# A change to a kernel

A Trainium2 kernel in raw Bass. Each change is traced through the code before it is run; then its result is given, and at the end why.

## The inputs

From the reference program:

~~~python
kernel_name = 'mk_seq_preln_d1_jaxref_r2_9c740d'
~~~

The reference program's inputs, by name, type and shape:

~~~text
L0_attn_x: float32 [8, 1024, 512]
L0_attn_W_DQ: float32 [512, 128]
L0_attn_W_UQ: float32 [128, 512]
L0_attn_W_QR: float32 [128, 256]
L0_attn_W_DKV: float32 [512, 128]
L0_attn_W_UK: float32 [128, 512]
L0_attn_W_UV: float32 [128, 512]
L0_attn_W_KR: float32 [512, 16]
L0_attn_W_O: float32 [512, 512]
L0_ffn_w_gate: float32 [1408, 512]
L0_ffn_w_up: float32 [1408, 512]
L0_ffn_w_down: float32 [512, 1408]
~~~

## The kernel

This version passes the check below. Parts that the changes do not touch are left out, as marked.

~~~python
from contextlib import ExitStack
import numpy as np
import concourse.bass as bass
from concourse import mybir
F32 = mybir.dt.float32
F32R = mybir.dt.float32r
I32 = mybir.dt.int32
U8 = mybir.dt.uint8
ALU = mybir.AluOpType
ACT = mybir.ActivationFunctionType
AX_X = mybir.AxisListType.X
P = 128
BANK = 512
S = 1024
D = 512
HEADS, DH, DR = 16, 32, 16
LAT = 128
DC = D // P
NI = 4
GROUPS = HEADS // NI
# ... lines 21 to 25 left out
SCALE = 1.0 / float(np.sqrt(np.float32(DH + DR)))
P_MAX = float(np.exp(CLIP * SCALE))
P_MIN = float(np.exp(-CLIP * SCALE))
def rope_tables():
    inv = np.power(np.float32(10000.0), -np.arange(0, DR, 2, dtype=np.float32) / np.float32(DR)).astype(np.float32)
    ang = np.arange(S, dtype=np.float32)[:, None] * inv
    cos, sin = np.cos(ang).T, np.sin(ang).T
    reps = P // (DR // 2)
    turn = np.tile(np.concatenate([-sin, sin]), (P // DR, 1))
    planes = [np.tile(-sin, (reps, 1)), np.tile(cos, (reps, 1)), np.tile(sin, (reps, 1)), turn]
    return np.ascontiguousarray(np.stack(planes).astype(np.float32))
def own(eng, sem, count):
    eng.wait_ge(sem, count)
# ... lines 39 to 43 left out
SCALES_STEPS, ROUND_STEPS = 4, 3
# ... lines 45 to 48 left out
def fp4_scales(dve, x, amax, scale, inv, sem, base):
    dve.tensor_reduce(amax, blocks_of(x), AX_X, ALU.max, apply_absolute_value=True).then_inc(sem, 1)
    own(dve, sem, base + 1)
    dve.tensor_scalar(scale, amax, SIXTH * MAGIC, MIN_SCALE * MAGIC, ALU.mult, ALU.max).then_inc(sem, 1)
    own(dve, sem, base + 2)
    dve.reciprocal(inv, scale).then_inc(sem, 1)
    own(dve, sem, base + 3)
    dve.tensor_scalar(inv, inv, TIES, None, ALU.mult).then_inc(sem, 1)
CODE_ZERO = 64.0
CODE_STEP = float(2 ** 23)
CODES = 4
CONSTANT_BYTES = float(np.frombuffer(bytes([64] * CODES), np.float32)[0])
def fp4_half_scales(dve, x, amax, scale, inv, sem, base):
    dve.tensor_reduce(amax, blocks_of(x), AX_X, ALU.max, apply_absolute_value=True).then_inc(sem, 1)
    own(dve, sem, base + 1)
    dve.tensor_scalar(scale, amax, SIXTH / 2, MIN_SCALE / 2, ALU.mult, ALU.max).then_inc(sem, 1)
    own(dve, sem, base + 2)
    dve.reciprocal(inv, scale).then_inc(sem, 1)
    own(dve, sem, base + 3)
    dve.tensor_scalar(inv, inv, TIES / CODE_STEP, None, ALU.mult).then_inc(sem, 1)
def fp4_round(dve, y, big, tmp, sem, base):
    bits = big.bitcast(I32)
    dve.tensor_scalar(bits, bits, EXPONENT, TOP_MANTISSA, ALU.bitwise_and, ALU.bitwise_or).then_inc(sem, 1)
    own(dve, sem, base + 1)
    dve.scalar_tensor_tensor(out=tmp, in0=big, scalar=1.5, in1=y, op0=ALU.max, op1=ALU.add).then_inc(sem, 1)
    own(dve, sem, base + 2)
    dve.scalar_tensor_tensor(out=y, in0=big, scalar=1.5, in1=tmp, op0=ALU.max, op1=ALU.subtract,
# ... lines 76 to 83 left out
class Front:
    def __init__(self, nc, ctx, t):
        def sb(name, shape, dt=F32):
            return ctx.enter_context(nc.sbuf_tensor("sb_" + name, shape, dt, side="right"))
        def sem(name):
            return ctx.enter_context(nc.semaphore(name))
        self.kq_raw = sb("kq_raw", [P, 2, S])
        self.qr = sb("qr0", [P, S], F32R)
        self.kr_hi, self.kr_lo = (sb(f"kr_{x}0", [P, S], F32R) for x in ("hi", "lo"))
        self.v = sb("v0", [P, S // P, P])
# ... lines 94 to 98 left out
        self.piece_amax, self.piece_scale, self.piece_inv = (sb(f"piece_{x}", [P, WP // QB])
                                                             for x in ("amax", "scale", "inv"))
        self.bound = sb("bound", [P, P])
        self.ones = sb("ones", [P, DH])
        self.s_cst = sem("cst")
        self.raw_loaded = sem("raw_loaded")
        self.loaded = [sem(f"group_loaded{s}") for s in range(2)]
# ... lines 106 to 112 stand in the diff
        for s in range(2):
            for c in range(2):
                sp.dma_start(self.rq_v[s, c, b, :, :, cols], self.r_out[:, half, s, c]).then_inc(self.stored[half], 16)
# ... lines 116 to 120 left out
        sp.dma_start(self.t["wq_all"][n], self.piece_y[:]).then_inc(self.piece_stored, 16)
    def load_raw(self, sp, g):
        for k in range(2):
# ... lines 124 to 133 stand in the diff
    def load_values(self, sp, g, done, v):
        sp.dma_start(v[:], self.t["v"][g].rearrange("(k p) d -> p k d", p=P)).then_inc(done, 16)
def projections(nc, t, B, front):
    with ExitStack() as ctx:
        def sb(name, shape, dt=F32):
            return ctx.enter_context(nc.sbuf_tensor("sb_" + name, shape, dt))
        def sem(name):
            return ctx.enter_context(nc.semaphore(name))
# ... lines 142 to 148 left out
        kr_raw = sb("kr_raw", [P, DC, DR])
# ... lines 150 to 154 left out
        moments = sb("moments", [P, 4, 2])
        vareps = sb("vareps", [P, 4])
        negmean = sb("negmean", [P, 4])
        rstd = sb("rstd", [P, 4])
        shift = sb("shift", [P, 4])
# ... lines 160 to 164 left out
        rope = sb("rope", [P, 4, S])
        turned_kr = sb("turned_kr", [DR, 2, BANK])
# ... lines 167 to 183 left out
        s_rstd = sem("rstd_done")
# ... lines 185 to 202 left out
        kq_v = t["kq"].rearrange("k (b m i) p t -> k b (i p) m t", m=GROUPS, i=NI)
# ... lines 204 to 231 left out
        def _(sp):
# ... lines 233 to 266 left out
            def body(n, b, half, last):
# ... lines 268 to 273 left out
                for s in range(2):
                    for copy in range(2):
                        sp.dma_start(t["kr"][s, b * 2 + copy, :, cols],
                                     kr_out[0:DR, half, s, :]).then_inc(stored[half], 16)
# ... lines 278 to 296 left out
        def _(pool):
            pool.memset(mhalf[:], -0.5).then_inc(s_rstd, 1)
            pool.sem_inc(rope_lo, 2)
            pool.wait_ge(s_rstd, 1)
            def inverse_deviation(m):
# ... lines 302 to 304 left out
                pool.tensor_tensor(rstd[:], vareps[:], mhalf[:], ALU.pow).then_inc(s_rstd, 1)
                own(pool, s_rstd, m * 2 + 2)
                pool.tensor_tensor(shift[:], negmean[:], rstd[:], ALU.mult).then_inc(s_rstd, 1)
# ... lines 308 to 314 left out
            def body(n, b, half, last):
                for k, name in enumerate(("KR", "R")):
# ... lines 317 to 325 left out
                    pool.tensor_tensor(lo, a, hi, ALU.subtract).then_inc(rope_lo, 1)
# ... lines 327 to 330 left out
        def _(act):
            def normalise(m, u):
                act.wait_ge(s_rstd, m * 2 + 3)
                for s in range(2):
                    j = 2 * u + s
                    i = act.activation(xhat[:, u, s, :], xin[:, u, s, :], ACT.Identity, bias=shift[:, j:j + 1],
                                       scale=rstd[:, j:j + 1])
                i.then_inc(xin_free, 1)
# ... lines 339 to 342 left out
            def round_x(u, number, ring_slot):
                act.wait_ge(ps_ready, number + 1)
                src = ring[ring_slot][:].rearrange("p s (c q) -> p s c q", c=DC)
                dst = xt_hi[:, :, u * 256:(u + 1) * 256].rearrange("p c (s q) -> p s c q", s=2)
                for s in range(2):
                    i = act.copy(dst[:, s], src[:, s])
                i.then_inc(act_hi, 1)
# ... lines 350 to 356 left out
            def body(n, b, half, last):
                units = units_of(last)
                act.wait_ge(stored[half], b * STORES1 + STORES1)
                for name in units:
# ... lines 361 to 379 left out
                    if name == ("R" if last else "K1"):
                        act.wait_ge(rope_sum, n * 2 + 1)
                        act.copy(kr_out[0:DR, half, 0, :].bitcast(F32R), turned_kr[:, 0, :]).then_inc(rope_hi, 1)
# ... lines 383 to 387 left out
        def _(dve):
# ... lines 389 to 392 left out
            def row_stats(m):
# ... lines 394 to 399 left out
                for j in range(4):
                    dve.bn_aggr(moments[:, j, :], stats[:, j, :]).then_inc(s_stat, 1)
                own(dve, s_stat, m * 10 + 8)
                if not (isinstance(m, int) and m == 0):
                    dve.wait_ge(s_rstd, m * 2 + 1)
                dve.tensor_scalar(negmean[:], moments[:, :, 0], -1.0, None, ALU.mult).then_inc(s_stat, 1)
                dve.tensor_scalar(vareps[:], moments[:, :, 1], LN_EPS, None, ALU.add).then_inc(s_stat, 1)
            def rest_of_x(u, where, hi_count, free_count):
                dve.wait_ge(act_hi, hi_count)
                src = ring[where][:].rearrange("p s (c q) -> p s c q", c=DC)
                dst = xt_lo[:, :, u * 256:(u + 1) * 256].rearrange("p c (s q) -> p s c q", s=2)
                hi = xt_hi[:, :, u * 256:(u + 1) * 256].rearrange("p c (s q) -> p s c q", s=2)
                for s in range(2):
                    i = dve.tensor_tensor(dst[:, s], src[:, s], hi[:, s].bitcast(F32), ALU.subtract)
                i.then_inc(dve_free, 1)
                if u == 1:
                    own(dve, dve_free, free_count)
                    dve.sem_inc(xt_done, 1)
            row_stats(0)
            dve.wait_ge(s_whi, 1)
            dve.tensor_tensor(w_lo[:, 0:O_KR], w_raw[:, 0:O_KR], w_hi[:, 0:O_KR].bitcast(F32),
                              ALU.subtract).then_inc(s_wlo, 1)
# ... lines 422 to 425 left out
            for parity in range(2):
                dve.tensor_copy(krw[:, :, 8 * parity:8 * parity + 8], kr_raw[:, :, parity:DR:2]).then_inc(s_kr, 1)
                dve.tensor_copy(krw[:, :, 40 - 8 * parity:48 - 8 * parity], kr_raw[:, :, parity:DR:2]).then_inc(s_kr, 1)
# ... lines 429 to 433 left out
            dve.tensor_tensor(w_lo[:, O_KR:NW], w_raw[:, O_KR:NW], w_hi[:, O_KR:NW].bitcast(F32),
                              ALU.subtract).then_inc(s_wlo, 1)
# ... lines 436 to 438 left out
            def quantise_first(n):
# ... lines 440 to 444 left out
                dve.tensor_tensor(y, blocks_of(piece_in[:]), spread(piece_inv[:], WP // QB),
                                  ALU.mult).then_inc(piece_ready, 1)
            def quantise_rest(n):
                own(dve, piece_ready, n + 1)
                dve.tensor_scalar(piece_big[:], piece_y[:], MAGIC, None, ALU.mult).then_inc(piece_magic, 1)
# ... lines 450 to 452 left out
                dve.tensor_tensor(y, y, spread(piece_scale[:], WP // QB), ALU.mult).then_inc(piece_done, 1)
            def body(n, b, half, last):
                units = units_of(last)
                his = [u for u in HI1 if u in units]
                for name in units:
# ... lines 458 to 461 left out
                    if name[0] == "C":
                        k = int(name[1])
                        dve.wait_ge(act_hi, hi_count)
                        dve.tensor_tensor(c_lo[:, k], ps[:, 0], c_hi[:, k].bitcast(F32),
                                          ALU.subtract).then_inc(dve_free, 1)
                    elif name == "KR":
# ... lines 468 to 470 left out
                        dve.tensor_tensor(turned_kr[:, 0, :], ps[0:DR, 0, :], rope[0:DR, 1, pos], ALU.mult)
                        dve.tensor_tensor(turned_kr[:, 1, :], ps[32:32 + DR, 0, :], rope[32:32 + DR, 3, pos],
                                          ALU.mult).then_inc(dve_free, 1)
                    elif name == "R":
# ... lines 475 to 477 left out
                        dve.tensor_tensor(turned[:, 0], ps[:, 0, :].unsqueeze(1).to_broadcast([P, 2, BANK]),
                                          rope[:, 1:3, pos], ALU.mult)
                        dve.tensor_tensor(turned[:, 1], ps[:, 1, :].unsqueeze(1).to_broadcast([P, 2, BANK]),
                                          rope[:, 0:2, pos], ALU.mult).then_inc(dve_free, 1)
                        if not last:
                            quantise_rest(n)
                    elif name[0] == "X":
                        rest_of_x(int(name[1]), slot(units, name), hi_count,
# ... lines 486 to 553 left out
            blocks(pe, body)
RING2 = 3
PROBS = 6
# ... lines 557 to 563 stand in the diff
TOTAL = "total"
DENOMS = [0, 1, 2, 3, 8, 9, 10, 11, TOTAL]
DENOMS_AT = {3: [0], 4: [1], 5: [2], 6: [3], 9: [8], 11: [9]}
# ... lines 567 to 576 left out
CHUNK = 2 * NI * S // P
class Ahead:
    def __init__(self, nc, ctx, t):
        def sb(name, shape, dt=F32):
            return ctx.enter_context(nc.sbuf_tensor("sb_" + name, shape, dt))
        def sem(name):
            return ctx.enter_context(nc.semaphore(name))
        self.ident = sb("ident3", [P, P])
        self.x1 = sb("x1", [P, 4, D])
# ... lines 586 to 611 left out
        self.inv_v = t["dinv"].rearrange("a p c -> (a p c)").rearrange("(b g i j q) -> b j i g q", g=GROUPS, i=NI, q=P,
# ... lines 613 to 621 left out
    def load_x(self, sp, b, j):
        i = j % 2
        b, j = (b + 1, j - TILES) if j >= TILES else (b, j)
        sp.dma_start(self.x1[:, j % 4, :], self.x_v[b, j]).then_inc(self.x_loaded[i], 16)
    def load_inverse(self, sp, b, j):
        b, j = (b + 1, j - TILES) if j >= TILES else (b, j)
        for i in range(NI):
            sp.dma_start(self.inv_in[i * DH:(i + 1) * DH],
                         self.inv_v[b, j, i].unsqueeze(0).to_broadcast([DH, GROUPS, P])).then_inc(self.inv_loaded, 16)
    def divide_tile(self, pool, i, inverses, loads):
# ... lines 632 to 634 left out
        pool.tensor_tensor(at, at, self.inv_in[:], ALU.mult).then_inc(self.at_divided, 1)
# ... lines 636 to 644 left out
def attention(nc, t, B, front, ahead):
    with ExitStack() as ctx:
        def sb(name, shape, dt=F32):
            return ctx.enter_context(nc.sbuf_tensor("sb_" + name, shape, dt))
        def sem(name):
            return ctx.enter_context(nc.semaphore(name))
# ... lines 651 to 653 left out
        split0 = [sb(f"{x}0", [P, S], F32R) for x in ("k_hi", "k_lo", "q_hi", "q_lo")]
        split1 = [sb(f"{x}1", [P, S], F32R) for x in ("k_hi", "k_lo", "q_hi", "q_lo")]
        low_probs = sb("probs", [P, PROBS - 2, NI, BANK])
# ... lines 657 to 659 left out
        qr = [front.qr, sb("qr1", [P, S], F32R)]
        kr_hi = [front.kr_hi, sb("kr_hi1", [P, S], F32R)]
        kr_lo = [front.kr_lo, sb("kr_lo1", [P, S], F32R)]
        v_sb = [front.v, sb("v1", [P, S // P, P])]
# ... lines 664 to 679 left out
        loaded = front.loaded
# ... lines 681 to 692 left out
        dn_v = t["dn"].rearrange("a p c -> (a p c)").rearrange("(g i q) -> g i q", i=NI, q=S)
# ... lines 694 to 706 left out
        def following(it2, s):
# ... lines 708 to 722 left out
        def _(sp):
            def load_raw(it2, s):
                g = it2 * 2 + s
                sp.wait_ge(raw_split, g * 2 + 2)
# ... lines 727 to 736 stand in the diff
                sp.wait_ge(w_done, it2 + 1)
                sp.dma_start(t["wq_all"][2 * B + it2], w_sb[:]).then_inc(w_stored, 16)
            def store(it2, s, half):
# ... lines 740 to 743 left out
                sp.dma_start(dn_v[it2 * 2 + s, :, half * BANK:(half + 1) * BANK],
                             d_sb[0:P:DH, :]).then_inc(d_stored[half], 16)
# ... lines 746 to 753 left out
            def body(it2, s, first, last):
                if not first:
                    store(*preceding(it2, s), 1)
                    if not last:
                        sp.wait_ge(pv_done, step_no(it2, s, 0) + PROBS)
                        load(*following(it2, s))
# ... lines 760 to 766 left out
                if last:
                    sp.dma_start(ahead.ident[:], t["ident"]).then_inc(ahead.s_id, 16)
                    sp.dma_start(ahead.x1[:], t["W_O"].rearrange("(c p) n -> p c n", p=P)).then_inc(ahead.s_wo, 16)
# ... lines 770 to 796 left out
        def _(pool):
            ahead.divide_tile(pool, 0, 16 * NI, 16)
        @block.scalar
        def _(act):
# ... lines 801 to 811 left out
            def exponentials(it2, s, k, first, between=None):
                number = step_no(it2, s, k)
                off = STEPS[k][2]
                if first and PROBS - 2 <= k < PROBS:
# ... lines 816 to 819 left out
                if k < PROBS and k - PROBS + NS in DENOMS and not first:
                    act.wait_ge(denoms_done, denom_no(*preceding(it2, s), DENOMS.index(k - PROBS + NS) + 1))
                for n, x in enumerate(SUMS):
                    if k - PROBS in x:
                        act.wait_ge(summed, sums(it2, s, n + 1))
                    if k - PROBS + NS in x and not first:
                        act.wait_ge(summed, sums(*preceding(it2, s), n + 1))
                for pair in range(2):
                    act.wait_ge(sc_ready, number * 2 + (pair + 1))
                    act.activation(probs(k)[:, 2 * pair:2 * pair + 2, off:BANK],
                                   scores[(2 * k + pair) % RING2][:, :, off:BANK], ACT.Exp,
                                   scale=SCALE).then_inc(sc_free, 1)
# ... lines 832 to 844 left out
            def body(it2, s, first, last):
                for k in range(NS):
# ... lines 847 to 864 left out
                    if last and 7 <= k < 7 + GROUPS:
                        if k == 7:
                            act.wait_ge(ahead.s_wo, 16)
                        act.copy(ahead.wo_hi[:, k - 7], ahead.x1[:, k - 7]).then_inc(ahead.s_wo_hi, 1)
# ... lines 869 to 873 left out
        def _(dve):
# ... lines 875 to 903 left out
            def rest_of_raw(it2, s, k):
                dve.wait_ge(raw_rounded, it2 * 4 + (s * 2 + k + 1))
                dve.tensor_tensor((k_lo, q_lo)[k][s][:], kq_raw[:, k], (k_hi, q_hi)[k][s][:].bitcast(F32),
                                  ALU.subtract).then_inc(raw_split, 1)
# ... lines 908 to 911 left out
            def rest_of_wo(c):
                dve.wait_ge(ahead.s_wo_hi, c + 1)
                dve.tensor_tensor(ahead.wo_lo[:, c], ahead.x1[:, c], ahead.wo_hi[:, c].bitcast(F32),
                                  ALU.subtract).then_inc(ahead.s_wo_lo, 1)
            def body(it2, s, first, last):
# ... lines 917 to 920 left out
                for k in range(NS):
# ... lines 922 to 948 left out
                    elif k == 10 and s == 1:
                        add_sums(it2, s, 1)
                        own(dve, w_rounded, rounded + 2)
                        dve.scalar_tensor_tensor(out=w_sb[:], in0=w_big[:], scalar=1.5, in1=w_tmp[:], op0=ALU.max,
                                                 op1=ALU.subtract, reverse1=True).then_inc(w_rounded, 1)
                    elif k == 3:
# ... lines 955 to 957 left out
                        dve.tensor_scalar(w_inv[:], w_inv[:], TIES, None, ALU.mult).then_inc(w_scaled, 1)
# ... lines 959 to 976 left out
                    elif k == 11 and s == 0:
# ... lines 978 to 981 left out
                        dve.tensor_tensor(w, blocks_of(w_in[:]), spread(w_inv[:], WP // QB), ALU.mult).then_inc(w_y, 1)
                    elif k == 11:
                        own(dve, w_rounded, rounded + 3)
                        dve.tensor_tensor(w, w, spread(w_scale[:], WP // QB), ALU.mult).then_inc(w_done, 1)
# ... lines 986 to 989 left out
        def _(pe):
            pe.sem_inc(pv_done, PROBS)
            pe.wait_ge(s_cst, 3)
            for n in range(WARM_UP):
                pe.matmul(ps_d[0:DH, 0:DH], ones[:], bound[:, 0:DH], start=True, stop=True)
            def score(it2, s, k):
                number = step_no(it2, s, k)
                half, j, off = STEPS[k]
                if k == 0:
                    pe.wait_ge(loaded[s], it2 * LOADS2 + LOADS2)
# ... lines 1000 to 1002 left out
                rounds = [(k_hi, q_hi), (k_lo, q_hi), (k_hi, q_lo), (kr_hi, qr), (kr_lo, qr)]
                pe.wait_ge(sc_free, number * 2 + 2)
                for n, (key, query) in enumerate(rounds):
                    for i in range(NI):
                        rows = slice(DH * i, DH * i + DH)
# ... lines 1008 to 1011 left out
            def weigh(it2, s, k):
# ... lines 1013 to 1018 left out
                for i in range(NI):
                    rows = slice(DH * i, DH * i + DH)
# ... lines 1021 to 1023 left out
            def denominators(it2, s, k):
# ... lines 1025 to 1035 left out
                for i in range(NI):
                    mm = pe.matmul(ps_d[DH * i:DH * i + DH, off:BANK], ones[:], src[:, i, off:BANK], start=start,
# ... lines 1038 to 1040 left out
            def body(it2, s, first, last):
                for k in range(NS):
                    if k + 1 < NS:
                        score(it2, s, k + 1)
                    elif not last:
                        score(*following(it2, s), 0)
                    if k > 0:
                        weigh(it2, s, k - 1)
                    elif not first:
# ... lines 1050 to 1064 left out
TILES = S // P
UNROLL3 = 4
PREP_SLOTS = 7
# ... lines 1068 to 1074 stand in the diff
            return ctx.enter_context(nc.sbuf_tensor("sb_" + name, shape, dt))
        def sem(name):
            return ctx.enter_context(nc.semaphore(name))
        ring = [ctx.enter_context(nc.psum_tensor(f"p3_ring{i}", [P, 2, BANK], F32)) for i in range(RING3 - 1)]
        ring.append(ahead.ps_od)
        ident, x1, at_in, stage = ahead.ident, ahead.x1, ahead.at_in, ahead.stage
# ... lines 1081 to 1084 left out
        tiles = B * S // P
        bodies = tiles // UNROLL3
        xq = sb("xq", [P, D])
        x_big = sb("x_big", [P, D])
        xt_hi, xt_lo = (sb(f"xq_{x}", [P, DC, P], F32R) for x in ("hi", "lo"))
        last_o, last_d = xq, x_big
# ... lines 1091 to 1104 left out
        code_zero = sb("code_zero", [P, 1])
        ht_hi, ht_lo = (sb(f"ht_{x}", [P, FC, P], F32R) for x in ("hi", "lo"))
        stats = sb("stats3", [P, 6])
# ... lines 1108 to 1113 stand in the diff
        all_denoms = B * GROUPS * len(DENOMS)
        h_inv = sb("h_inv", [P, F // QB])
        h_scale = sb("h_scale", [P, 3 * (P // CODES)])
# ... lines 1117 to 1119 left out
        last_stored = sem("last_stored")
        ps_ready = sem("p3_ps_ready")
        ps_free = sem("p3_ps_free")
        ln_steps = sem("ln_steps")
        stats_seen = sem("stats_seen")
# ... lines 1125 to 1130 stand in the diff
        h_scaled = sem("h_scaled")
        h_y = sem("h_y")
        h_magic = sem("h_magic")
        h_round = sem("h_round")
# ... lines 1135 to 1137 left out
        constants = sem("ffn_constants")
# ... lines 1139 to 1150 left out
        def exists(q, r):
            return not isinstance(q, int) or 0 <= q * UNROLL3 + r < tiles
# ... lines 1153 to 1165 left out
        def count(q, r, each, plus=0):
            return q * (UNROLL3 * each) + (r * each + plus)
# ... lines 1168 to 1182 left out
        last_dn = t["dn"].rearrange("a p c -> (a p c)").rearrange("(g i q) -> g i q", i=NI, q=S)[B * GROUPS - 1, :, BANK:S]
# ... lines 1184 to 1206 left out
        def _(sp):
            def store(b, j):
# ... lines 1209 to 1212 left out
                sp.dma_start(out_v[b, j], x1[:, r % 4, :]).then_inc(stored[r % 4], 16)
            def by_blocks(sc):
                return sc.rearrange("c (a r) -> a c r", r=P // CODES)
            def store_x_scale(q, r):
                sp.wait_ge(x_turned_done, count(q, r, 1, 1))
                sp.dma_start(by_blocks(x_sc), x_turned[:]).then_inc(x_scale_stored, 16)
            def spread_x_scale(q, r):
                sp.wait_ge(x_scale_stored, count(q, r, 16, 16))
                sp.dma_start(x_spread[:], x_sc.unsqueeze(1).to_broadcast([P // CODES, CODES, P])
                             ).then_inc(x_spread_loaded, 16)
            def spread_h_scale(q, r, s):
                sp.wait_ge(h_turned_done, count(q, r, 3, s + 1))
                sp.dma_start(by_blocks(h_sc[s]), h_turned[:, s]).then_inc(h_scale_stored, 16)
                sp.wait_ge(h_scale_stored, count(q, r, 48, 16 * s + 16))
                if s < 2:
                    sp.dma_start(h_spread[s], h_sc[s].unsqueeze(1).to_broadcast([P // CODES, CODES, P])
                                 ).then_inc(h_spread_loaded[0], 16)
                else:
                    for c in range(3):
                        blocks = h_sc[s, c * P // QB:(c + 1) * P // QB]
                        sp.dma_start(h_spread[s][:, c, :], blocks.unsqueeze(1).to_broadcast([P // QB, QB, P])
                                     ).then_inc(h_spread_loaded[1], 16)
            sp.wait_ge(ahead.s_wo_lo, GROUPS)
            ahead.load_x(sp, 0, 0)
            for n in range(PREP_SLOTS, len(jobs)):
                earlier = [m for m in range(n) if slot_of(m) == slot_of(n)]
# ... lines 1239 to 1247 stand in the diff
                    sp.dma_start(t["at"][B * GROUPS - 1, :, BANK:S], last_o[:]).then_inc(last_stored, 16)
                    sp.wait_ge(d_copied, 1)
                    sp.dma_start(last_dn, last_d[0:P:DH, :]).then_inc(last_stored, 16)
            sp.wait_ge(ps_free, number(0, -1, "WO") + RING3 + 1)
            sp.wait_ge(last_stored, 32)
# ... lines 1253 to 1257 left out
            def body(b, j):
                q, r = b * HALF + j // UNROLL3, j % UNROLL3
                if exists(q, r + 2):
                    sp.wait_ge(stored[(r + 2) % 4], count(q, (r + 2) // 4 * 4, 4, 16))
                    ahead.load_x(sp, b, j + 2)
# ... lines 1263 to 1276 stand in the diff
                    sp.wait_ge(ahead.chunk_inverted, 2 * B)
                    ahead.store_chunk(sp, 2 * B - 1)
# ... lines 1279 to 1290 left out
            for i in range(4):
                sp.wait_ge(stored[i], 16 * (bodies + 1))
# ... lines 1293 to 1299 stand in the diff
                pool.sem_inc(stored[i], 16)
            def divide(q, r):
                ahead.divide_tile(pool, r % 2, count(q, r, 16 * NI, 16 * NI), count(q, r // 2 * 2, 8, 16))
            def rest_of_attention(q, r):
# ... lines 1304 to 1311 stand in the diff
                pool.wait_ge(h_scaled, count(q, r, 3 * SCALES_STEPS, (s + 1) * SCALES_STEPS))
                pool.tensor_tensor(x, x, spread(h_inv[:, a // QB:b // QB], (b - a) // QB), ALU.mult).then_inc(h_y, 1)
            def rest_of_x(q, r):
                pool.wait_ge(x_hi, count(q, r, 1, 1))
                pool.tensor_tensor(xt_lo[:], x_values, xt_hi[:].bitcast(F32), ALU.subtract).then_inc(x_rest, 1)
            def rest_of_hidden(q, r, j):
                a, b = HT_CHUNKS[j]
                pool.wait_ge(ht_rounded, count(q, r, 2, j + 1))
                pool.tensor_tensor(ht_lo[:, a:b], values(j), ht_hi[:, a:b].bitcast(F32), ALU.subtract).then_inc(ht_rest, 1)
            divide(0, 1)
            inverse_deviation(0, 0)
            rest_of_attention(0, 1)
            rest_of_x(0, 0)
# ... lines 1325 to 1346 stand in the diff
        @block.scalar
        def _(act):
            def round_attention(q, r):
                act.wait_ge(ahead.at_divided, count(q, r, 1, 1))
# ... lines 1351 to 1358 stand in the diff
            def magic_h(q, r, s):
                a, b = SLICES[s]
                act.wait_ge(h_y, count(q, r, 3, s + 1))
                if not (flags(q, r)[0] and s < 2):
                    act.wait_ge(h_round, count(q, r, 3 * ROUND_STEPS, (s - 1) * ROUND_STEPS))
                act.mul(h_big[:, h_slot(r, s), 0:b - a], h[:, a:b], MAGIC).then_inc(h_magic, 1)
# ... lines 1365 to 1368 left out
            def code_x(q, r):
                act.wait_ge(x_chain, count(q, r, X_STEPS, X_STEPS))
                act.activation(x_codes[:].bitcast(U8), xq[:], ACT.Identity, bias=code_zero[:],
                               scale=CODE_STEP).then_inc(x_coded, 1)
            def code_hidden(q, r, s):
                a, b = SLICES[s]
                act.wait_ge(h_round, count(q, r, 3 * ROUND_STEPS, (s + 1) * ROUND_STEPS))
                if s < 2:
                    out, codes = h_codes[s].bitcast(U8), h[:, a:b]
                else:
                    out = bytes_of(h_codes[s])[:, 0:(b - a) // P]
                    codes = h[:, a:b].rearrange("p (c q) -> p c q", q=P)
                act.activation(out, codes, ACT.Identity, bias=code_zero[:], scale=CODE_STEP).then_inc(h_coded, 1)
            def round_x(q, r, it):
                act.wait_ge(ps_free, number(*it, "XT") + RING3 + 1)
                act.copy(xt_hi[:], x_values).then_inc(x_hi, 1)
            def round_hidden(q, r, j):
                a, b = HT_CHUNKS[j]
                act.wait_ge(ps_free, number(q, r, f"HT{j}") + RING3 + 1)
                act.copy(ht_hi[:, a:b], values(j)).then_inc(ht_rounded, 1)
# ... lines 1389 to 1395 stand in the diff
            for n in range(GATE_JOBS):
                round_job(n)
                if n == 0:
                    act.copy(last_o[:], ring[3][:, 0]).then_inc(o_copied, 1)
# ... lines 1400 to 1418 stand in the diff
                        round_job(n)
# ... lines 1420 to 1445 stand in the diff
                round_hidden(bodies - 1, UNROLL3, j)
        @block.vector
        def _(dve):
# ... lines 1449 to 1452 left out
            def residual(q, r, it):
                ps = read_out(*it, "WO")
                dve.wait_ge(ahead.x_loaded[r % 2], count(q, r // 2 * 2, 8, 16))
                x = x1[:, r % 4, :]
                dve.tensor_tensor(x, ps[:, 0, :], x, ALU.add).then_inc(ps_free, 1)
                own(dve, ps_free, number(*it, "WO") + RING3 + 1)
                dve.bn_stats(stats[:], x).then_inc(ln_steps, 1)
                own(dve, ln_steps, count(q, r, 3, 1))
                dve.sem_inc(stats_seen, 1)
                dve.bn_aggr(moments[:], stats[:]).then_inc(ln_steps, 1)
                own(dve, ln_steps, count(q, r, 3, 2))
# ... lines 1464 to 1480 stand in the diff
                return dve.scalar_tensor_tensor(out=out, in0=bytes_of(words)[:, 0:out.shape[1]],
                                                scalar=CODE_ZERO, in1=scales, op0=ALU.subtract, op1=ALU.mult)
            def shared(scales):
                return scales.unsqueeze(1).to_broadcast([P, CODES, P])
            def decode_x(q, r, it):
                dve.wait_ge(x_spread_loaded, count(q, r, 16, 16))
                words = read_out(*it, "XT")[:, 0, 0:P]
                decode(x_values, words, shared(x_spread[:])).then_inc(ps_free, 1)
            def hidden(q, r, s):
                a, b = SLICES[s]
                ps = ring[where(q, r, f"G{s}")]
                dve.wait_ge(silu_done, count(q, r, 3, s + 1))
                dve.tensor_tensor(h[:, a:b], ps[:, 1, 0:b - a], h[:, a:b], ALU.mult).then_inc(ps_free, 1)
                own(dve, ps_free, number(q, r, f"G{s}") + RING3 + 1)
                n = slice(a // QB, b // QB)
                fp4_half_scales(dve, h[:, a:b], amax[:, 0:(b - a) // QB], h_scale[:, n], h_inv[:, n], h_scaled,
                                count(q, r, 3 * SCALES_STEPS, s * SCALES_STEPS))
                dve.transpose(h_turned[:, s], h_scale[:, s * P // CODES:(s + 1) * P // CODES]).then_inc(h_turned_done, 1)
            def round_hidden(q, r, s):
                a, b = SLICES[s]
                dve.wait_ge(h_magic, count(q, r, 3, s + 1))
                fp4_round(dve, h[:, a:b], h_big[:, h_slot(r, s), 0:b - a], h[:, a:b], h_round,
                          count(q, r, 3 * ROUND_STEPS, s * ROUND_STEPS))
            def decode_hidden(q, r, j):
                dve.wait_ge(h_spread_loaded[j], count(q, r - 1, (32, 48)[j], (32, 48)[j]))
                ps = read_out(q, r, f"HT{j}")
                if j == 0:
                    for s in range(2):
                        i = decode(h_values[:, CODES * s:CODES * s + CODES], ps[:, 0, s * P:s * P + P],
                                   shared(h_spread[s]))
                else:
                    i = decode(rest_q, ps[:, 0, 0:P], h_spread[2])
                i.then_inc(ps_free, 1)
            def result(q, r):
                ps = read_out(q, r + 1, "DN")
                x = x1[:, r % 4, :]
                dve.tensor_tensor(x, ps[:, 0, :], x, ALU.add).then_inc(ps_free, 1)
            def rest_of_job(n):
# ... lines 1519 to 1536 stand in the diff
                first = flags(q, r)[0]
                if following:
                    residual(q, r + 1, (q, r))
                if exists(q, r - 1):
                    decode_hidden(q, r, 0)
                if first:
                    for n in range(GATE_JOBS, 24):
                        rest_of_job(n)
                if following:
                    x_to_y(q, r + 1)
# ... lines 1547 to 1569 stand in the diff
                if first:
                    dve.wait_ge(ahead.chunk_loaded, 16 * 2 * B)
                    ahead.invert_chunk(dve)
            iterations(dve, body)
            for j in range(2):
                decode_hidden(bodies - 1, UNROLL3, j)
            result(bodies - 1, 3)
        @block.tensor
        def _(pe):
# ... lines 1579 to 1582 left out
            def project(q, r, it):
                ps = start(*it, "WO")
                pe.wait_ge(at_rest, count(q, r, 1, 1))
# ... lines 1586 to 1591 left out
            def gate_up(q, r, s):
                a0, b0 = SLICES[s]
                ps = start(q, r, f"G{s}")
                if s == 0:
                    pe.wait_ge(x_rest, count(q, r, 1, 1))
# ... lines 1597 to 1608 left out
            def turn_x(q, r, it):
                ps = start(*it, "XT")
                pe.wait_ge(x_coded, count(q, r, 1, 1))
                pe.transpose(ps[:, 0, 0:P], x_codes[:], ident[:]).then_inc(ps_ready, 1)
            def turn_hidden(q, r, j):
                ps = start(q, r, f"HT{j}")
                pe.wait_ge(h_coded, count(q, r - 1, 3, 2 + j))
# ... lines 1616 to 1618 left out
            def down(q, r):
                ps = start(q, r + 1, "DN")
                pe.wait_ge(ht_rest, count(q, r, 2, 2))
# ... lines 1622 to 1640 left out
            pe.wait_ge(ahead.s_id, 16)
            pe.wait_ge(ahead.s_wo_lo, GROUPS)
            for n in range(GATE_JOBS):
# ... lines 1644 to 1650 stand in the diff
                following = exists(q, r + 1)
                if following:
                    project(q, r + 1, (q, r))
                for s in range(3):
                    if s < 2 and exists(q, r - 1):
                        turn_hidden(q, r, s)
                    gate_up(q, r, s)
                if following:
                    turn_x(q, r + 1, (q, r))
                if exists(q, r - 1):
# ... lines 1661 to 1665 left out
def latent_attention_block(nc, x, w_dq, w_uq, w_qr, w_dkv, w_uk, w_uv, w_kr, w_o, w_all, ident, rope, out):
    B = x.shape[0]
    def scratch(name, shape):
# ... lines 1669 to 1675 stand in the diff
             h_sc=scratch("h_sc", (3, P // CODES, P)), wq_all=scratch("wq_all", w_all.shape))
    with ExitStack() as ctx:
        with ExitStack() as front_ctx:
# ... lines 1679 to 1704 left out
~~~

## The check

Each version is built for the chip and then run in the instruction-level simulator with its race detector on. The run must end, and the outputs must be finite and agree with the reference within bounds. A version can fail by a data race, a semaphore race, a deadlock, NaN or inf, wrong values, a read of memory that it has not written, or a refusal by the build. The simulator fills memory that was never written with NaN and refuses most reads of bytes that still belong to an earlier tile. The race detector takes semaphore waits and drains, with what follows from them, as order. Queue order serves between TensorE's matmuls and transposes, except in the row-tile case below; on another engine it does not order a compute instruction's write after an earlier compute instruction's read, whatever the distance. It also counts as data races, when nothing orders them, two engines on one PSUM bank and 32-partition quadrant, reads included; two matmuls from different row tiles of one tiling mode into one bank and quadrant; and two Pool instructions in which different Q7 cores both read or both write the same 16 partitions, the cores being counted from each operand's start partition. A wait on an engine's compute instruction covers its earlier compute instructions. Most reads of SBUF or PSUM bytes last written under another tensor's name are refused, padding included.

## Change 1, to the kernel above

~~~diff
--- before.py
+++ after.py
@@ -106,7 +106,7 @@
         self.stored = [sem(f"stored{h}") for h in range(2)]
         self.piece_stored = sem("piece_stored")
         self.t = t
-        self.rq_v = t["rq"].rearrange("s (b h) (c f) t -> s c b h f t", h=HEADS, c=2)
+        self.rq_v = t["rq"].rearrange("(b h) s (c f) t -> s c b h f t", h=HEADS, c=2)
         self.v_v = t["v"].rearrange("(b g) (t p) d -> b t p g d", g=GROUPS, p=P)
     def store_rope(self, sp, b, half):
         cols = slice(half * BANK, (half + 1) * BANK)
@@ -124,10 +124,8 @@
             sp.dma_start(self.kq_raw[:, k], self.t["kq"][k, bass.ds(g * NI, NI)].rearrange("i p t -> (i p) t")
                          ).then_inc(self.raw_loaded, 16)
     def load_queries(self, sp, g, done, qr):
-        for i in range(NI):
-            for hl in range(2):
-                sp.dma_start(qr[DH * i + DR * hl:DH * i + DR * hl + DR].bitcast(F32),
-                             self.t["rq"][hl, g * NI + i]).then_inc(done, 16)
+        sp.dma_start(qr[:].bitcast(F32), self.t["rq"][bass.ds(g * NI, NI)].rearrange("i s f t -> (i s f) t")
+                     ).then_inc(done, 16)
     def load_key(self, sp, hl, it2, done, kr):
         sp.dma_start(kr[:].bitcast(F32), self.t["kr"][hl, it2].unsqueeze(0).to_broadcast([P // DR, DR, S])
                      ).then_inc(done, 16)
@@ -557,7 +555,7 @@
 HALF = S // BANK
 STEPS = [(half, j, max(0, P * (j - 4 * half))) for half in range(HALF) for j in range(4 * half + 4)]
 NS = len(STEPS)
-LOADS2 = 11 * 16
+LOADS2 = 4 * 16
 SUMS = [(4, 5), (6, 7)]
 TOTAL_STEP = NS - 1
 WARM_UP = 32
@@ -727,10 +725,10 @@
                 front.load_raw(sp, g)
             def load(it2, s):
                 g = it2 * 2 + s
-                front.load_queries(sp, g, loaded[s], qr[s])
                 for hl, kr in enumerate((kr_hi, kr_lo)):
                     front.load_key(sp, hl, it2, loaded[s], kr[s])
                 front.load_values(sp, g, loaded[s], v_sb[s])
+                front.load_queries(sp, g, loaded[s], qr[s])
             def load_piece(it2):
                 sp.dma_start(w_in[:], t["w_all"][2 * B + it2]).then_inc(w_loaded, 16)
             def store_piece(it2):
@@ -1068,7 +1066,7 @@
 GATE_JOBS = 2 * FC
 SLICES = [(0, 512), (512, 1024), (1024, F)]
 HT_CHUNKS = [(0, 8), (8, FC)]
-X_STEPS = 1 + SCALES_STEPS + 1 + ROUND_STEPS
+X_STEPS = SCALES_STEPS + 1 + ROUND_STEPS
 def feed_forward(nc, t, B, ahead):
     with ExitStack() as ctx:
         def sb(name, shape, dt=F32):
@@ -1108,6 +1106,9 @@
         moments = sb("moments3", [P, 2])
         vareps = sb("vareps3", [P, 1])
         rstd = sb("rstd3", [P, 1])
+        shift = sb("shift3", [P, 1])
+        negmean = sb("negmean3", [P, 1])
+        minus = sb("minus_one", [P, 1])
         mhalf = sb("mhalf3", [P, 1])
         amax, x_scale, x_inv = (sb(f"x_{n}", [P, D // QB]) for n in ("amax", "scale", "inv"))
         all_weighed = PROBS + B * GROUPS * NS
@@ -1125,6 +1126,7 @@
         result_seen = sem("result_seen")
         s_rstd = sem("rstd3_done")
         x_chain = sem("x_chain")
+        x_normed = sem("x_normed")
         x_magic = sem("x_magic")
         x_hi = sem("x_hi")
         silu_done = sem("silu_done")
@@ -1239,9 +1241,9 @@
                 if earlier:
                     sp.wait_ge(turned, earlier[-1] + 1)
                 ahead.load_job(sp, n, slot(n))
-                if n == 15:
+                if n == 18:
                     store_x_scale(0, 0)
-                if n == 18:
+                if n == 20:
                     spread_x_scale(0, 0)
                 if n == 11:
                     sp.wait_ge(o_copied, 1)
@@ -1263,14 +1265,15 @@
                 if exists(q, r + 3):
                     sp.wait_ge(ps_free, number(q, r, "WO") + RING3 + 1)
                     ahead.load_tile(sp, b, j + 3)
+                if exists(q, r + 1):
+                    store_x_scale(q, r + 1)
+                    spread_x_scale(q, r + 1)
+                for s in range(2):
+                    spread_h_scale(q, r, s)
                 if exists(q, r + 3):
                     sp.wait_ge(ahead.at_divided, count(q, r, 1, 3))
                     ahead.load_inverse(sp, b, j + 3)
-                if exists(q, r + 1):
-                    store_x_scale(q, r + 1)
-                    spread_x_scale(q, r + 1)
-                for s in range(3):
-                    spread_h_scale(q, r, s)
+                spread_h_scale(q, r, 2)
                 if exists(q, r - 1):
                     store(b, j - 1)
                 if isinstance(b, int) and (b, j) == (0, 1):
@@ -1293,7 +1296,9 @@
         @block.gpsimd
         def _(pool):
             pool.memset(mhalf[:], -0.5).then_inc(s_rstd, 1)
+            pool.memset(minus[:], -1.0).then_inc(constants, 1)
             pool.wait_ge(s_rstd, 1)
+            pool.wait_ge(constants, 1)
             pool.memset(code_zero[:], CODE_ZERO).then_inc(constants, 1)
             pool.memset(h_scale[:, F // QB:], 1.0).then_inc(constants, 1)
             for i in range(4):
@@ -1304,8 +1309,12 @@
                 pool.wait_ge(at_rounded, count(q, r, 1, 1))
                 pool.tensor_tensor(at_lo[:], at_in[:, r % 2], at_hi[:].bitcast(F32), ALU.subtract).then_inc(at_rest, 1)
             def inverse_deviation(q, r):
+                pool.wait_ge(ln_steps, count(q, r, 3, 2))
+                pool.tensor_tensor(negmean[:], moments[:, 0:1], minus[:], ALU.mult).then_inc(s_rstd, 1)
                 pool.wait_ge(ln_steps, count(q, r, 3, 3))
                 pool.tensor_tensor(rstd[:], vareps[:], mhalf[:], ALU.pow).then_inc(s_rstd, 1)
+                own(pool, s_rstd, count(q, r, 3, 3))
+                pool.tensor_tensor(shift[:], negmean[:], rstd[:], ALU.mult).then_inc(s_rstd, 1)
             def hidden_y(q, r, s):
                 a, b = SLICES[s]
                 x = blocks_of(h[:, a:b])
@@ -1325,22 +1334,25 @@
             def body(q, r):
                 if exists(q, r + 1):
                     inverse_deviation(q, r + 1)
+                if exists(q, r - 1):
+                    if exists(q, r + 1):
+                        pool.wait_ge(x_chain, count(q, r + 1, X_STEPS, SCALES_STEPS + 1))
+                    rest_of_hidden(q, r - 1, 0)
+                hidden_y(q, r, 0)
+                pool.wait_ge(h_round, count(q, r, 3 * ROUND_STEPS, ROUND_STEPS))
+                if exists(q, r - 1):
+                    rest_of_hidden(q, r - 1, 1)
                 if exists(q, r + 2):
                     divide(q, r + 2)
-                if exists(q, r - 1):
-                    rest_of_hidden(q, r - 1, 0)
                 if flags(q, r)[0]:
                     pool.wait_ge(ps_ready, number(q, r, "G1") + 1)
                     pool.memset(h_codes[2], CONSTANT_BYTES).then_inc(constants, 1)
-                hidden_y(q, r, 0)
+                hidden_y(q, r, 1)
+                if exists(q, r + 1):
+                    rest_of_x(q, r + 1)
+                hidden_y(q, r, 2)
                 if exists(q, r + 2):
                     rest_of_attention(q, r + 2)
-                if exists(q, r - 1):
-                    rest_of_hidden(q, r - 1, 1)
-                hidden_y(q, r, 1)
-                hidden_y(q, r, 2)
-                if exists(q, r + 1):
-                    rest_of_x(q, r + 1)
             iterations(pool, body)
             for j in range(2):
                 rest_of_hidden(bodies - 1, 3, j)
@@ -1351,8 +1363,11 @@
                 if exists(q, r - 1):
                     act.wait_ge(ps_ready, number(q, r - 2, "WO") + 1)
                 act.copy(at_hi[:], at_in[:, r % 2]).then_inc(at_rounded, 1)
+            def normalise(q, r):
+                act.wait_ge(s_rstd, count(q, r, 3, 4))
+                act.activation(xq[:], x1[:, r % 4, :], ACT.Identity, bias=shift[:], scale=rstd[:]).then_inc(x_normed, 1)
             def magic_x(q, r):
-                act.wait_ge(x_chain, count(q, r, X_STEPS, 1 + SCALES_STEPS + 1))
+                act.wait_ge(x_chain, count(q, r, X_STEPS, SCALES_STEPS + 1))
                 if exists(q, r - 1):
                     act.wait_ge(x_rest, count(q, r, 1))
                 act.mul(x_big[:], xq[:], MAGIC).then_inc(x_magic, 1)
@@ -1389,7 +1404,7 @@
             def round_job(n):
                 act.wait_ge(turned, n + 1)
                 act.copy(split_at(n)[0], job_out(n)).then_inc(hi, 1)
-            act.wait_ge(constants, 2)
+            act.wait_ge(constants, 3)
             act.wait_ge(ahead.pv_done, all_weighed)
             act.wait_ge(ahead.denoms_done, all_denoms)
             act.copy(last_d[:], ring[3][:, 1]).then_inc(d_copied, 1)
@@ -1400,19 +1415,25 @@
                 if n == 5:
                     round_attention(0, 1)
                 if n == 8:
+                    act.wait_ge(last_stored, 32)
+                    normalise(0, 0)
+                if n == 11:
                     magic_x(0, 0)
-                if n == 11:
+                if n == 14:
                     code_x(0, 0)
-                if n == 18:
+                if n == 20:
                     round_x(0, 0, (0, -1))
             def body(q, r):
                 first = flags(q, r)[0]
+                following = exists(q, r + 1)
+                if following:
+                    normalise(q, r + 1)
                 if exists(q, r - 1):
                     round_hidden(q, r, 0)
                 if first:
                     for n in range(GATE_JOBS, 25):
                         round_job(n)
-                if exists(q, r + 1):
+                if following:
                     magic_x(q, r + 1)
                 if first:
                     for n in range(25, FIRST_LATE):
@@ -1420,26 +1441,26 @@
                 silu_of(q, r, 0)
                 if exists(q, r - 1):
                     round_hidden(q, r, 1)
-                if exists(q, r + 1) and not first:
-                    code_x(q, r + 1)
                 if first:
                     for n in range(FIRST_LATE, len(jobs)):
                         round_job(n)
                         if n == 30:
                             code_x(q, r + 1)
+                magic_h(q, r, 0)
+                if following and not first:
+                    code_x(q, r + 1)
                 silu_of(q, r, 1)
-                magic_h(q, r, 0)
+                code_hidden(q, r, 0)
                 if exists(q, r + 2):
                     round_attention(q, r + 2)
                 silu_of(q, r, 2)
-                code_hidden(q, r, 0)
                 magic_h(q, r, 1)
+                if following:
+                    round_x(q, r + 1, (q, r))
                 magic_h(q, r, 2)
-                if exists(q, r + 1):
-                    round_x(q, r + 1, (q, r))
                 code_hidden(q, r, 1)
                 if first:
-                    act.wait_ge(constants, 3)
+                    act.wait_ge(constants, 4)
                 code_hidden(q, r, 2)
             iterations(act, body)
             for j in range(2):
@@ -1464,17 +1485,14 @@
                 dve.tensor_scalar(vareps[:], moments[:, 1:2], LN_EPS, None, ALU.add).then_inc(ln_steps, 1)
             def x_to_y(q, r):
                 n = count(q, r, X_STEPS)
-                dve.wait_ge(s_rstd, count(q, r, 1, 2))
-                dve.tensor_scalar(xq[:], x1[:, r % 4, :], moments[:, 0:1], rstd[:], ALU.subtract,
-                                  ALU.mult).then_inc(x_chain, 1)
-                own(dve, x_chain, n + 1)
-                fp4_half_scales(dve, xq[:], amax[:], x_scale[:], x_inv[:], x_chain, n + 1)
-                own(dve, x_chain, n + 1 + SCALES_STEPS)
+                dve.wait_ge(x_normed, count(q, r, 1, 1))
+                fp4_half_scales(dve, xq[:], amax[:], x_scale[:], x_inv[:], x_chain, n)
+                own(dve, x_chain, n + SCALES_STEPS)
                 dve.transpose(x_turned[:], x_scale[:]).then_inc(x_turned_done, 1)
                 x = blocks_of(xq[:])
                 dve.tensor_tensor(x, x, spread(x_inv[:], D // QB), ALU.mult).then_inc(x_chain, 1)
             def x_to_q(q, r):
-                n = count(q, r, X_STEPS, 2 + SCALES_STEPS)
+                n = count(q, r, X_STEPS, 1 + SCALES_STEPS)
                 dve.wait_ge(x_magic, count(q, r, 1, 1))
                 fp4_round(dve, xq[:], x_big[:], xq[:], x_chain, n)
             def decode(out, words, scales):
@@ -1519,18 +1537,17 @@
                 d_hi, d_lo = split_at(n)
                 dve.wait_ge(hi, n + 1)
                 dve.tensor_tensor(d_lo, job_out(n), d_hi.bitcast(F32), ALU.subtract).then_inc(lo, 1)
-            dve.wait_ge(constants, 2)
+            dve.wait_ge(constants, 3)
             dve.tensor_tensor(at_lo[:], at_in[:, 0], at_hi[:].bitcast(F32), ALU.subtract).then_inc(at_rest, 1)
             for n in range(GATE_JOBS):
                 rest_of_job(n)
                 if n == 3:
                     residual(0, 0, (0, -1))
-                if n == 5:
-                    dve.wait_ge(last_stored, 32)
+                if n == 8:
                     x_to_y(0, 0)
-                if n == 9:
+                if n == 12:
                     x_to_q(0, 0)
-                if n == 17:
+                if n == 19:
                     decode_x(0, 0, (0, -1))
             def body(q, r):
                 following = exists(q, r + 1)
@@ -1547,23 +1564,23 @@
                 if first:
                     for n in range(24, FIRST_LATE):
                         rest_of_job(n)
+                if exists(q, r - 1):
+                    decode_hidden(q, r, 1)
                 hidden(q, r, 0)
                 if first:
                     for n in range(FIRST_LATE, 30):
                         rest_of_job(n)
                 if following:
                     x_to_q(q, r + 1)
-                if exists(q, r - 1):
-                    decode_hidden(q, r, 1)
                 if first:
                     for n in range(30, len(jobs)):
                         rest_of_job(n)
+                round_hidden(q, r, 0)
                 hidden(q, r, 1)
-                round_hidden(q, r, 0)
+                if following:
+                    decode_x(q, r + 1, (q, r))
                 hidden(q, r, 2)
                 round_hidden(q, r, 1)
-                if following:
-                    decode_x(q, r + 1, (q, r))
                 round_hidden(q, r, 2)
                 if exists(q, r - 1):
                     result(q, r - 1)
@@ -1644,7 +1661,7 @@
                 turn_weights(n)
                 if n == 3:
                     project(0, 0, (0, -1))
-                if n == 13:
+                if n == 16:
                     turn_x(0, 0, (0, -1))
             pe.wait_ge(lo, GATE_JOBS)
             def body(q, r):
@@ -1669,7 +1686,7 @@
         return nc.dram_tensor(name, shape, F32, kind="Internal").ap()
     t = dict(x=x, W_DQ=w_dq, W_UQ=w_uq, W_QR=w_qr, W_DKV=w_dkv, W_UK=w_uk, W_UV=w_uv, W_KR=w_kr, W_O=w_o,
              w_all=w_all, ident=ident, rope=rope, out=out,
-             kq=scratch("kq", (2, B * HEADS, DH, S)), rq=scratch("rq", (2, B * HEADS, DR, S)),
+             kq=scratch("kq", (2, B * HEADS, DH, S)), rq=scratch("rq", (B * HEADS, 2, DR, S)),
              kr=scratch("kr", (2, 2 * B, DR, S)), v=scratch("v", (B * GROUPS, S, P)),
              at=scratch("at", (B * GROUPS, P, S)), dn=scratch("dn", (2 * B, P, CHUNK)),
              dinv=scratch("dinv", (2 * B, P, CHUNK)), x_sc=scratch("x_sc", (P // CODES, P)),
~~~

### Trace

1. Hunks in order.
- `rq` becomes `(B*HEADS, 2, DR, S)`, with a new `rq_v` view.
- `load_queries` becomes one DMA, `LOADS2` goes from 11*16 to 4*16, and the query load moves last.
- `X_STEPS` drops by one. New `[P,1]` tiles are `shift`, `negmean` and `minus`; the new semaphore is `x_normed`.
- SP: `store_x_scale(0,0)` and `spread_x_scale(0,0)` move to n 18 and 20. In the body, `load_inverse` moves behind two h-scale spreads.
- Pool: `minus` memset on `constants`; `inverse_deviation` now makes three `s_rstd` increments; the body is reordered.
- ACT: new `normalise` writes `xq`; `constants` waits go to 3 and 4; the body is reordered.
- DVE: `x_to_y` loses its first op. The body moves `decode_hidden(q, r, 1)` before `hidden(q, r, 0)` and `decode_x` before `hidden(q, r, 2)`.
- PE: only `turn_x(0,0)` moves, from n 13 to 16.

2. Is the query layout right? Old row 32i+16hl+f came from `rq[hl, g*4+i, f]`. The new `"i s f t -> (i s f) t"` gives row 32i+16s+f from `rq[g*4+i, s, f]`. The store goes through the rearranged view with s, c, b, h in the same roles, so the data agree. DMAs per step are 2 keys + 1 value + 1 query = 4, so 64 matches `LOADS2`. Closed.

3. `s_rstd`: the memset gives 1. For tile 0, negmean gives 2, rstd 3, shift 4. `own(pool, s_rstd, count(q, r, 3, 3))` waits for 3, so both inputs of shift are complete; `normalise` waits for 4. For tile 5 (q=1, r=1) the base is 15, the waits are 18 and 19, and the increments end at 19. Closed.

4. Are `moments`, `negmean`, `rstd` and `shift` overwritten too early? `bn_aggr` for tile r+1 follows `x_to_y` of tile r on DVE. That one waited for `x_normed`, behind the ACT read of `shift` and `rstd`, behind Pool's three ops. Pool's next writes wait for `ln_steps` from that later residual. Every write-after-read is covered by waits.

5. `constants`: minus 1, code_zero 2, h_scale 3, `h_codes[2]` 4. The ACT and DVE waits of 3 and the late wait of 4 fit. `minus` is complete before use by `pool.wait_ge(constants, 1)`.

6. `xq` in `normalise`: the first trip waits `last_stored` 32, since `last_o = xq`. SP stores those at n = 11, which needs an early `turned` count and no result of `normalise`. Later, tile r+1's write must follow `code_x` of tile r. `code_x` -> `x_coded` -> `turn_x` -> `decode_x` -> `ps_free` -> `round_x`, and `round_x` precedes `normalise` on ACT. Closed.

7. Prologue cycle? ACT normalise at 8, DVE `x_to_y` at 8, ACT magic at 11, DVE `x_to_q` at 12, ACT code at 14, PE turn at 16, DVE decode at 19, ACT round at 20. Each consumer stands no earlier than its producer. `spread_x_scale` at SP n = 20 needs only older `turned` counts. The mapping behind `job_out` is left out; `rest_of_job` increments `lo`, not `ps_free`, so the ring count is not disturbed by it.

8. Body cycles? Pool waits for `h_round` of slice 0 before `divide(q, r+2)`. DVE round 0 needs `magic_h` 0, which needs `hidden_y` 0, which Pool issued before that wait. ACT `round_attention(q, r+2)` comes after `magic_h` 0. Pool's `rest_of_x` needs `round_x`, whose `ps_free` count needs the DVE product of `hidden(q, r, 2)`. That product needs `silu_of(q, r, 2)`, earlier on ACT. No cycle appears.

9. Is `ps_free` still counted in ring order? PE's body is unchanged: WO, HT0, G0, HT1, G1, G2, XT, then DN by `down`. Old DVE freed in that same order. Let WO have number n with all units present. New DVE frees WO, HT0, HT1, G0, G1, XT, G2, DN. `number` itself is left out, but untouched. Old DVE issued `hidden(q, r, 2)` with its own wait before `decode_x`, so the threshold for G2 could not include XT's increment. To cover G2's own write it had to be the count including G2, that is the sixth free.

10. Do PE slots suffer? XT (n+6) reuses G0's slot after three frees, now WO, HT0, HT1. However, `turn_x` also waits for `x_coded`, which follows `x_to_q` on DVE, behind `hidden(q, r, 0)`. Next HT0 reuses G2's slot after six frees, which no longer include G2. Its `h_coded` wait follows `magic_h` 2 on ACT, which needs `h_y` 3 and so the slice-2 scales. Those two close by other chains.

11. Does `hidden`'s own wait still cover its write? The lines are
`dve.tensor_tensor(h[:, a:b], ps[:, 1, 0:b - a], h[:, a:b], ALU.mult).then_inc(ps_free, 1)` and
`own(dve, ps_free, number(q, r, f"G{s}") + RING3 + 1)`.
For s = 2 the wait asks for six frees. By then WO, HT0, HT1, G0, G1 and XT have given six, since `decode_x` came just before. The wait can pass while the G2 multiply is in flight.
The next instruction is `dve.tensor_reduce(amax, blocks_of(x), ...)` in `fp4_half_scales`, reading `h[:, 1024:F]`, with no other wait in front. The first body already does this: `following` is true at (0, 0), and XT is freed before G2 there whether or not HT units are counted.

12. The same holds for s = 0 from the second body on: the threshold is three frees, now met by WO, HT0 and the moved HT1 decode, so G0's product is not waited for. s = 1 is fifth in both orders and remains covered.

13. Could DVE queue order serve instead? The Trainium skill's VectorE page says that the DRAIN does not make a same-engine read-after-write safe. Between compute instructions, the check's detector takes queue order alone only for TensorE's matmuls and transposes, the row-tile case excepted. So the write of `h` and the reduction's read are unordered.

14. Weighing: layout, counts, `xq` reuse and liveness close. The broken item is the `ps_free` threshold in `hidden`, met by XT's or HT1's increment instead of the multiply's own. It arises in the first FFN body on every schedule. The forecast is a DVE read-after-write data race on `h`, first for slice 2 of the first tile. The remaining doubt is the left-out `number`.

Verdict before the run: it fails with a data race (chance of passing: 14 in 100).

### Result

The version failed with a data race.

~~~text
RaceCondition: Single-core race (core 0)
READ(sb_stage) without proper synchronization with prior op WRITE(sb_stage) which is DVE instruction #1564, but this READ is only synchronized with DVE instructions through #1563.
Prior Instruction I-8178 : DVE TensorTensor wait:S[silu_done]>=3 out=[dt.float32@sb_stage_set+1024:[[3584, 128], [1, 384]]] in=[dt.float32@p3_ring1_set+512:[[1024, 128], [1, 384]], dt.float32@sb_stage_set+1024:[[3584, 128], [1, 384]]] op=AluOpType.mult  update:S[p3_ps_free]++1
Current Instruction I-8180 : DVE TensorReduce wait:S[p3_ps_free]>=10 out=[dt.float32@sb_x_amax_set:[[32, 128], [1, 24]]] in=[dt.float32@sb_stage_set+1024:[[3584, 128], [16, 24], [1, 16]]] op=AluOpType.max axis=AxisListType.X apply_absolute_value=True  update:S[h_scaled]++1
~~~

## Trying a fix

Steps 9, 11 and 12 found it: I-8180 waits for `p3_ps_free` 10, but the moved `decode_x` supplies that count, not I-8178. Slice 0 slips likewise behind HT1. The threshold must count those early frees; correcting it in `hidden` keeps the new DVE order.

~~~diff
--- before.py
+++ after.py
@@ -1510,5 +1510,6 @@
                 dve.wait_ge(silu_done, count(q, r, 3, s + 1))
                 dve.tensor_tensor(h[:, a:b], ps[:, 1, 0:b - a], h[:, a:b], ALU.mult).then_inc(ps_free, 1)
-                own(dve, ps_free, number(q, r, f"G{s}") + RING3 + 1)
+                early = int((s == 0 and exists(q, r - 1)) or (s == 2 and exists(q, r + 1)))
+                own(dve, ps_free, number(q, r, f"G{s}") + RING3 + 1 + early)
                 n = slice(a // QB, b // QB)
                 fp4_half_scales(dve, h[:, a:b], amax[:, 0:(b - a) // QB], h_scale[:, n], h_inv[:, n], h_scaled,
~~~

Slice 2 of the first tile now waits for 11, its own free; slice 0 counts HT1 whenever a preceding tile exists. The multiplies are already issued, so neither wait can deadlock. PE thresholds remain out of order, but `x_coded`, `h_coded`, `x_rest` and `ht_rest` appear to cover the affected slots. The left-out `number` and aliases behind `values` are the main risks, along with another hidden race; a pass is more likely than not. Chance of passing: 73 in 100.

The patched version passed the check.

The pass confirms that the recounted thresholds order both reductions in the simulator; the version was not run on a chip. The patch cures the fault: each wait includes its own multiply's increment, with no order added beyond that and the moved decodes kept. No run tested the slice 0 term alone. That PE's out-of-order thresholds are covered by other waits was argued partly from left-out lines. `number` also sets waits on `ps_ready`, which follow PE's unchanged body order, so the recount belongs in the waits on `ps_free`.

## Why change 1 failed

Rule, from the code: `hidden` orders its reduction only by a count on shared `ps_free`, so that count must include its own multiply. Before the change the evictions on DVE ran in the order of `number`, and the threshold was the multiply's own increment.

A chip may be exposed too: the VectorE page says the DRAIN does not make a same-engine read-after-write safe, with stale tail columns measured in a copy; this pair is not run on one.

The trace in hindsight. Step 11 decided it, resting on the order in step 9. The definition of `number` is left out; the threshold in the message settles that doubt for slice 2. Step 7 is false in "needs only older `turned` counts": `spread_x_scale` also waits `sp.wait_ge(x_scale_stored, count(q, r, 16, 16))`, here 16, which `store_x_scale(0, 0)` raises after waiting for `x_turned_done` from `x_to_y`. No cycle follows, as `x_to_y` stands at n 8 and the store at n 18. Step 12 has the right arithmetic, but its fault was never shown by a run; the patched version raises that threshold as well.

To carry over. When evictions that increment one shared counter are reordered, recount every wait on that counter, on the other engines as well as the one by which an engine covers its own write, since other evictions' increments may now meet it before the one it stands for; where they do, raise the threshold or let another wait (or, for the evicting engine's own read, an explicit drain) give the order.
